# A change to a kernel

A Trainium2 kernel in raw Bass. Each change is traced through the code before it is run; then its result is given, and at the end why.

## The inputs

From the reference program:

~~~python
kernel_name = 'mk_gps_d2_gnn_r16_a26f34'
~~~

The reference program's inputs, by name, type and shape:

~~~text
x: float32 [3125, 256]
src: int32 [100000]
dst: int32 [100000]
edge_weight: float32 [100000]
L0_gnn_W_self: float32 [256, 256]
L0_gnn_W_neighbor: float32 [256, 256]
L0_gnn_bias: float32 [256]
L0_mix_W_qkv: float32 [256, 768]
L0_mix_b_qkv: float32 [768]
L0_mix_W_out: float32 [256, 256]
L0_mix_b_out: float32 [256]
L0_ffn_W1: float32 [256, 1024]
L0_ffn_b1: float32 [1024]
L0_ffn_Wg: float32 [1024, 8]
L0_ffn_bg: float32 [8]
L0_ffn_Wd: float32 [8, 1024, 256]
L0_ffn_bd: float32 [8, 256]
L1_gnn_weight: float32 [256, 256]
L1_gnn_bias: float32 [256]
L1_mix_Wq: float32 [256, 256]
L1_mix_bq: float32 [256]
L1_mix_Wk: float32 [256, 256]
L1_mix_bk: float32 [256]
L1_mix_Wv: float32 [256, 256]
L1_mix_bv: float32 [256]
L1_mix_Wo: float32 [256, 256]
L1_mix_bo: float32 [256]
L1_mix_W1: float32 [256, 1024]
L1_mix_b1: float32 [1024]
L1_mix_W2: float32 [1024, 256]
L1_mix_b2: float32 [256]
L1_mix_ln1_g: float32 [256]
L1_mix_ln1_b: float32 [256]
L1_mix_ln2_g: float32 [256]
L1_mix_ln2_b: float32 [256]
L1_ffn_Wg: float32 [256, 8]
L1_ffn_bg: float32 [8]
L1_ffn_W1: float32 [8, 256, 512]
L1_ffn_b1: float32 [8, 512]
L1_ffn_W2: float32 [8, 512, 256]
L1_ffn_b2: float32 [8, 256]
~~~

## The kernel

This version passes the check below. Parts that the changes do not touch are left out, as marked.

~~~python
import math
from contextlib import ExitStack
import concourse.bass as bass
from concourse import mybir
F32 = mybir.dt.float32
BF16 = mybir.dt.bfloat16
I32 = mybir.dt.int32
ALU = mybir.AluOpType
ACT = mybir.ActivationFunctionType
AX = mybir.AxisListType
N, E, D = 3125, 100000, 256
B = 125
NB = N // B
NT = E // B
KC = D // 128
GS, GR = 6, 6
CH = GS * GR
NTP = NT + CH
MAXCH = -(-NT // CH)
TR, TC = 100, NT // 100
# ... lines 21 to 27 left out
G = 5
NS = NB // G
HALVES = ((0, 3 * B), (3 * B, G * B))
PT = 2 * B
# ... lines 32 to 38 stand in the diff
    eng.wait_ge(sem, n)
    eng.sem_clear(sem)
class Chain:
    def __init__(self, eng, sem):
        self.eng, self.sem, self.n = eng, sem, 0
    def __call__(self, ins):
        ins.then_inc(self.sem, 1)
        self.n += 1
        self.eng.wait_ge(self.sem, self.n)
    def restart(self):
        if self.n:
            self.eng.sem_clear(self.sem)
        self.n = 0
def program(nc, a, out):
    ctx = ExitStack()
    with ctx:
        def sb(name, shape, dt=F32):
            return ctx.enter_context(nc.sbuf_tensor(name, shape, dt))
        def sem(name):
            return ctx.enter_context(nc.semaphore(name))
        def pair(name):
            return [sem(name + "0"), sem(name + "1")]
        banks = [ctx.enter_context(nc.psum_tensor(f"bank{i}", [128, 512], F32)) for i in range(8)]
        ps_agg, ps_kv = banks[0], banks[7]
        ps_t, ps_h, ps_y = banks[1:3], banks[3:5], banks[5:7]
# ... lines 64 to 69 left out
        rows_x = nc.dram_tensor("rows_x", (N, D), F32).ap()
        sorted_in = nc.dram_tensor("sorted_in", (E0 * CAP, D), F32).ap()
        sorted_out = nc.dram_tensor("sorted_out", (ALLP * PT, D), F32).ap()
        tile_min = nc.dram_tensor("tile_min", (TR, TC), F32).ap()
        tile_max = nc.dram_tensor("tile_max", (TR, TC), F32).ap()
        block_lo = nc.dram_tensor("block_lo", (NB, 1), I32).ap()
        block_n = nc.dram_tensor("block_n", (NB, 1), I32).ap()
# ... lines 77 to 90 left out
        src_i = sb("src_i", [B, NTP], I32)
        lo_tab = sb("lo_tab", [1, NB], I32)
        n_tab = sb("n_tab", [1, NB], I32)
        cum_tab = sb("cum_tab", [1, NB + 1], I32)
        cum_f = sb("cum_f", [1, NB + 1])
        n_f = sb("n_f", [1, NB])
        idx_cur = sb("idx_cur", [B, CH], I32)
        dst_cur = sb("dst_cur", [B, CH])
        w_cur = sb("w_cur", [B, CH])
        xg = sb("xg", [B, CH, D + 1])
        oh = sb("oh", [B, CH, B])
        inv_out = sb("inv_out", [B, NB])
        pos_f = sb("pos_f", [B, 2, NB])
        pos_up = sb("pos_up", [B, 2, NB])
        pos_out = sb("pos_out", [B, 2, NB])
        pos_tab = sb("pos_tab", [B, 2, NB], I32)
        pos_cur = sb("pos_cur", [B, 2, G], I32)
        pos_get = sb("pos_get", [B, 2, G], I32)
        p_tab = sb("p_tab", [B, NB])
        p_cur = sb("p_cur", [B, G])
        cnt = sb("cnt", [B, E0])
        count = sb("count", [B, E0])
        pair_msk = sb("pair_msk", [B, E0, MAXP])
# ... lines 114 to 116 left out
        before_tab = sb("before_tab", [1, E0], I32)
        tail_tab = sb("tail_tab", [1, E0], I32)
        pair_tab = sb("pair_tab", [1, E0], I32)
# ... lines 120 to 143 left out
        def cut(at, n, parts=B):
            return arena[0:parts, at:at + n]
        row_a = cut(0, 2560).rearrange("p (i n) -> p i n", i=G)
        row_b = cut(2560, 3840).rearrange("p (i n) -> p i n", i=G)
        x1, y, f_out = (cut(n, 1280).rearrange("p (i n) -> p i n", i=G) for n in (6400, 7680, 8960))
        x_in = cut(8960, PT // B * D).rearrange("p (i n) -> p i n", i=2)
        y_out = cut(8960 + PT // B * D, PT // B * D).rearrange("p (i n) -> p i n", i=2)
        t4 = cut(10240, 2500, 128).rearrange("p (k n) -> p k n", k=4)
        ht = cut(12740, 5000, 128).rearrange("p (j n) -> p j n", j=8)
        ek = cut(12740, 2560).rearrange("p (i n) -> p i n", i=G)
# ... lines 154 to 159 stand in the diff
        agg_s = sb("agg_s", [B, G, D + 1])
        kvf = cut(17740, 512, 128)
# ... lines 162 to 170 left out
        blk, blk_i = sb("blk", [NB, 3]), sb("blk_i", [NB, 2], I32)
        st4 = sb("st4", [128, KC, 2])[:, :, :]
        st2 = sb("st2", [128, 2])
        def scratch(rows, at, n):
# ... lines 175 to 184 stand in the diff
        l_x, l_edge, l_w0, l_wh, l_l1, l_c, l_b1 = (
            sem(n) for n in ("x_loaded", "edges_loaded", "w_mix0_loaded", "w_hid0_loaded", "w_layer1_loaded",
                             "w_c_loaded", "b1_loaded"))
        const_full, edge_f_full, edge_ps_full, edge_ps_free = (
            sem(n) for n in ("consts_made", "edges_as_float", "edge_turn_full", "edge_turn_free"))
        minmax_full, minmax_stored, minmax_loaded, tile_iota, scratch_free, tabs_full = (
            sem(n) for n in ("tile_range_made", "tile_range_stored", "tile_range_loaded", "tile_numbers_made",
                             "edge_rows_free", "edge_tables_made"))
        blk_full, blk_stored, blk_loaded, cum_full = (
            sem(n) for n in ("block_range_made", "block_range_stored", "block_range_loaded", "chunk_sums_made"))
        feat0_full, feat0_stored = sem("feat0_made"), sem("feat0_stored")
        deg_full, deg_free, deg_ps_full = pair("degree_onehot_full"), pair("degree_onehot_free"), sem("degree_counted")
        xg_clear, w_prep, w_prep_ps, w_prep2, setup_done = (
            sem(n) for n in ("gather_buffer_clear", "w_prep", "w_prep_ps", "w_prep2", "setup_done"))
        xg_full = [sem(f"rows_full{k}") for k in range(GR)]
        xg_free = [sem(f"rows_free{k}") for k in range(GR)]
        oh_full, oh_free, idx_full = sem("onehot_full"), sem("onehot_free"), sem("indices_full")
        agg_full, agg_free = sem("agg_ps_full"), sem("agg_ps_free")
        t_act, t_free = pair("turned_ps_full"), pair("turned_ps_free")
        h_act, h_dve, h_free = pair("hidden_ps_full"), pair("proj_ps_full"), pair("hidden_ps_free")
        y_dve, y_free = pair("y_ps_full"), pair("y_ps_free")
        ps_full = sem("ps_stage_full")
        t_full = sem("turned_full")
        v_full = sem("vector_stage_full")
        ht_full = pair("hidden_full")
        act_in, act_out = sem("act_in"), sem("act_out")
        sums_full = sem("sums_over_nodes_full")
        k4_full, k4_used = sem("key4_full"), sem("keys_used")
        aggt_free, aggs_ready, aggs_in = sem("agg_rows_stored"), sem("step_aggs_stored"), sem("step_aggs_loaded")
        w_full, w_free = pair("expert_w_full"), pair("expert_w_free")
        xa_in, xa_used = sem("x_rows_loaded"), sem("x_rows_used")
        rowa_full, rowa_free, rowa_in, rowa_used = (
            sem(n) for n in ("row_a_full", "row_a_stored", "row_a_loaded", "row_a_used"))
        rowb_full, rowb_free, rowb_in, rowb_used = (
# ... lines 219 to 226 stand in the diff
            sem(n) for n in ("sorted_rows_loaded", "sorted_rows_used", "results_full", "results_out"))
        fout_full, fout_free = sem("f_out_full"), sem("f_out_stored")
        loop_a_done, loop_b_done, feat1_done = sem("loop_a_done"), sem("loop_b_done"), sem("feat1_done")
        dve_s, act_s = sem("vector_steps"), sem("scalar_steps")
        def rows(ap, s):
            return ap[ds(s * (G * B), G * B), :].rearrange("(i p) d -> p i d", p=B)
        def wview(w):
            return w.rearrange("(c p) n -> p c n", p=128)
# ... lines 235 to 240 stand in the diff
        def flat(ap):
            return ap.rearrange("p a d -> p (a d)")
# ... lines 243 to 245 left out
        def _(sp):
            for s in (rowa_free, rowb_free, fout_free, rowx_free, yout_free, aggt_free):
                sp.sem_inc(s, 16)
            sp.sem_inc(xin_free, 1)
            def sorted_rows(layer):
                sp.wait_ge(routes_full, layer + 1)
                sp.wait_ge(rowx_free, 16)
                sp.wait_ge(scattered, 16 * NB * (1, 3)[layer])
                for e in range(E0):
                    tail = sp.value_load(tail_tab[0:1, e:e + 1], min_val=CAP * e, max_val=CAP * e + N)
                    for i in range(PT // B):
                        sp.dma_start(sorted_in[ds(tail + B * i, B), :], zeros[:, :]).then_inc(tails_stored, 16)
                sp.wait_ge(tails_stored, 16 * E0 * (PT // B) * (layer + 1))
                for e in range(E0):
                    n = sp.value_load(pair_tab[0:1, e:e + 1], min_val=1, max_val=MAXP)
# ... lines 261 to 266 stand in the diff
            sp.dma_start(wqkvs[:, :, 0:3 * D], wview(a["L0_mix_W_qkv"])).then_inc(l_w0, 16)
            sp.dma_start(wqkvs[:, :, 3 * D:4 * D], wview(a["L0_gnn_W_self"])).then_inc(l_w0, 16)
# ... lines 269 to 303 left out
            with sp.Fori(0, NS) as s:
                take(sp, xa_used)
                sp.dma_start(x1, rows(a["x"], s)).then_inc(xa_in, 16)
                sp.dma_start(y, rows(feat0, s)).then_inc(xa_in, 16)
                take(sp, rowa_full)
                sp.dma_start(rows(rows_a, s), row_a).then_inc(rowa_free, 16)
            take(sp, loop_a_done)
            sp.dma_start(b1_col[:, :], a["L0_ffn_b1"].rearrange("(j p) -> p j", p=128)).then_inc(l_b1, 16)
            with sp.Fori(0, NS) as s:
                take(sp, rowa_used)
                sp.dma_start(row_a, rows(rows_a, s)).then_inc(rowa_in, 16)
                take(sp, aggs_ready)
                sp.dma_start(agg_s[:, :, 0:D], rows(agg_rows0, s)).then_inc(rowa_in, 16)
                take(sp, rowx_full)
                sp.dma_start(rows(rows_x, s), x1).then_inc(rowx_free, 16)
            sorted_rows(0)
            with sp.Fori(0, NS) as s:
                take(sp, rowx_used)
                sp.dma_start(x1, rows(rows_x, s)).then_inc(rowx_in, 16)
                take(sp, rowb_full)
                sp.dma_start(rows(rows_b, s), row_b).then_inc(rowb_free, 16)
                take(sp, fout_full)
                sp.dma_start(rows(feat1, s), f_out).then_inc(fout_free, 16)
# ... lines 327 to 337 left out
            with sp.Fori(0, NS) as s:
                take(sp, rowb_used)
                sp.dma_start(row_b, rows(rows_b, s)).then_inc(rowb_in, 16)
                take(sp, rowx_full)
                sp.dma_start(rows(rows_x, s), x1).then_inc(rowx_free, 16)
            with sp.Fori(0, NS) as s:
                take(sp, rowx_used)
                take(sp, rowx_free, 16)
                sp.dma_start(x1, rows(rows_x, s)).then_inc(aggs_in, 16)
                take(sp, aggs_ready)
                sp.dma_start(agg_s[:, :, :], rows(agg_rows1, s)).then_inc(aggs_in, 16)
# ... lines 349 to 360 stand in the diff
            for i, n in enumerate(("dst", "src")):
                pool.dma_start(e_i32[i], a[n].rearrange("(q n) -> q n", q=TR)).then_inc(l_edge, 16)
# ... lines 363 to 369 left out
            pool.iota(region[:, :], [[CAP, E0]], base=0, channel_multiplier=0, allow_small_or_imprecise_dtypes=True)
            pool.iota(pair_at[:, :], [[PT, MAXP]], base=0, channel_multiplier=0, allow_small_or_imprecise_dtypes=True)
# ... lines 372 to 376 left out
            pool.memset(dst_f[:, NT:], -1.0)
            pool.memset(w_f[:, NT:], 0.0)
            chain(pool.memset(src_i[:, NT:], 0))
            chain.restart()
            pool.sem_inc(const_full, 1)
            take(pool, scratch_free)
            pool.iota(t_iot, [[1, NT]], base=0, channel_multiplier=0,
                      allow_small_or_imprecise_dtypes=True).then_inc(tile_iota, 1)
            take(pool, xg_clear)
            chain(pool.memset(xg[:, :, D:D + 1], 1.0))
            chain.restart()
            pool.wait_ge(feat0_stored, 80)
            pool.wait_ge(blk_loaded, 32)
            def gather(b, feat):
                n = pool.value_load(n_tab[0:1, ds(b, 1)], min_val=1, max_val=MAXCH)
                lo = pool.value_load(lo_tab[0:1, ds(b, 1)], min_val=0, max_val=NT - 1)
                with pool.Fori(0, n) as c:
                    t0 = nc.s_assert_within(pool.snap(lo + c * CH), 0, NT - 1,
                                            skip_runtime_bounds_check_because="a block's chunks start inside its span")
                    for k in range(GR):
                        take(pool, xg_free[k])
                        pool.tensor_copy(idx_cur[:, GS * k:GS * k + GS],
                                         src_i[:, ds(t0 + GS * k, GS)]).then_inc(idx_full, 1)
                        take(pool, idx_full)
                        for s in range(GS * k, GS * k + GS):
                            pool.indirect_dma_start(
                                xg[:, s, 0:D], None, feat,
                                bass.IndirectOffsetOnAxis(ap=idx_cur[:, s:s + 1], axis=0)).then_inc(xg_full[k], 16)
# ... lines 405 to 415 left out
            def scatter(n):
                take(pool, pos_full)
                for k in range(n):
                    for i in range(G):
# ... lines 420 to 427 stand in the diff
                for k, dst in enumerate(dsts):
# ... lines 429 to 435 stand in the diff
                expert_w(0, e)
            with pool.Fori(0, NS - 2) as s:
                with pool.Fori(0, AB) as i:
                    gather(s * AB + AA * NS + i, feat0)
                scatter(1)
            with pool.Fori(AA * NS + AB * (NS - 2), NB) as b:
                gather(b, feat0)
            scatter(1)
            scatter(1)
            for e in range(2, E0):
# ... lines 446 to 452 stand in the diff
            with pool.Fori(0, AB * NS + 1) as b:
                gather(b, feat1)
            with pool.Fori(AB * NS + 1, NB) as b:
                gather(b, feat1)
                scatter(2)
            scatter(2)
# ... lines 459 to 466 stand in the diff
                return pe.matmul(o, w, r, start=first, stop=last, skip_group_check=not check)
            def zero(ps, cols, start, stop):
                return mm(ps[:, 0:cols], zero_w[:, :], zero_r[:, 0:cols], start, stop, False)
            def turn(ps, at, src, n=B):
                return pe.transpose(ps[:, at:at + n], src, ident[0:n, 0:n])
            def turn_rows(*srcs):
                for i in range(G):
                    take(pe, t_free[i % 2])
                    for n, src in enumerate(srcs):
                        for c in range(KC):
                            last = turn(ps_t[i % 2], B * (KC * n + c), src[:, i, 128 * c:128 * c + 128])
                    last.then_inc(t_act[i % 2], 1)
            def turned(i):
                pe.wait_ge(t_full, i + 1)
                if i == G - 1:
                    pe.sem_clear(t_full)
            def at(k, i):
                return t4[:, k, B * i:B * i + B]
            pe.wait_ge(const_full, 1)
            for s in xg_free + [oh_free, agg_free] + t_free + h_free + y_free:
# ... lines 487 to 499 left out
            for r in range(KC):
                for c in range(KC):
                    last = turn(ps_y[0], 128 * (KC * r + c), wqkvs[:, r, 2 * D + 128 * c:2 * D + 128 * c + 128], 128)
# ... lines 503 to 508 left out
            for c in range(KC):
                last = mm(ps_t[0][0:B, 0:D], bv_rows[:, c, :], wo[:, c, :], c == 0, c == KC - 1)
            last.then_inc(w_prep_ps, 1)
            take(pe, setup_done)
            def aggregate(b, cols, before):
                first = pe.value_load(cum_tab[0:1, ds(b, 1)], min_val=0, max_val=MAXCH * NB)
                n = pe.value_load(n_tab[0:1, ds(b, 1)], min_val=1, max_val=MAXCH)
                take(pe, agg_free)
                zero(ps_agg, cols, True, False)
                with pe.Fori(0, n) as c:
                    take(pe, oh_full)
                    landed = pe.snap((before + first + c + 1) * (16 * GS))
                    for k in range(GR):
                        pe.wait_ge(xg_full[k], landed)
                        for s in range(GS * k, GS * k + GS):
                            last = mm(ps_agg[0:B, 0:cols], oh[:, s, :], xg[:, s, 0:cols], False, False, False)
# ... lines 525 to 527 left out
            def degrees():
                for j in range(2):
                    take(pe, deg_full[j])
                    for t in range(DT):
                        last = mm(ps_kv[0:B, 0:NB], oh_lo[j][:, t, :], oh_hi[j][:, t, :], False, False, False)
                    last.then_inc(deg_free[j], 1)
            def hidden(w, slot, k0=0):
                for j in range(w.shape[2] // 128):
                    for half, (lo, hi) in enumerate(HALVES):
                        take(pe, h_free[half])
                        for c in range(KC):
                            last = mm(ps_h[half][:, 0:hi - lo], w[:, c, 128 * j:128 * j + 128], t4[:, c, lo:hi],
                                      c == 0, c == KC - 1)
                        last.then_inc(h_act[half], 1)
            def gates(lhs, n):
                take(pe, t_free[0])
                for i in range(G):
                    for j in range(n):
                        last = mm(ps_t[0][0:B, 8 * i:8 * i + 8], lhs(j, i), wg[:, j, :], j == 0, j == n - 1)
                last.then_inc(ps_full, 1)
            def ranks():
                take(pe, v_full)
                take(pe, t_free[0])
                for i in range(G):
                    o = ps_t[0][0:B, E0 * i:E0 * i + E0]
# ... lines 553 to 555 left out
                for i in range(G):
# ... lines 557 to 573 stand in the diff
                            for c in range(KC):
# ... lines 575 to 580 stand in the diff
                            for j in range(n):
# ... lines 582 to 587 stand in the diff
            with pe.Fori(0, NS) as s:
# ... lines 589 to 603 left out
                take(pe, t_free[0])
                for c in range(KC):
                    for i in range(G):
                        last = mm(ps_t[0][:, c:c + 1], ek[:, i, D + 128 * c:D + 128 * c + 128], ones[0:B, 0:1],
                                  i == 0, i == G - 1)
                last.then_inc(ps_full, 1)
                for i in range(G):
                    for c in range(KC):
                        last = mm(ps_kv[:, D * c:D * c + D], ek[:, i, 128 * c:128 * c + 128], f_out[:, i, :],
# ... lines 613 to 618 left out
            for r in range(KC):
                for c in range(KC):
                    last = turn(ps_y[0], 128 * (KC * r + c), kvf[:, D * r + 128 * c:D * r + 128 * c + 128], 128)
# ... lines 622 to 632 left out
            def layer0(s, more):
# ... lines 634 to 640 stand in the diff
                    turned(i)
                    take(pe, y_free[i % 2])
# ... lines 643 to 649 stand in the diff
                    turned(i)
# ... lines 651 to 660 stand in the diff
                for i in range(G):
# ... lines 662 to 676 left out
            with pe.Fori(0, NS - 2) as s:
                layer0(s, AB)
            layer0(NS - 2, AB - 1)
# ... lines 680 to 683 left out
            with pe.Fori(0, NS):
# ... lines 685 to 687 left out
            pe.wait_ge(l_c, 16 * 14)
# ... lines 689 to 694 stand in the diff
                    turned(i)
                    take(pe, h_free[i % 2])
# ... lines 697 to 703 stand in the diff
                    turned(i)
                    take(pe, y_free[i % 2])
# ... lines 706 to 725 stand in the diff
                for i in range(G):
# ... lines 727 to 739 left out
            with pe.Fori(0, NS) as s:
                mixer(s)
            with pe.Fori(AB * NS, NB - 2) as b:
# ... lines 743 to 747 left out
        def _(act):
            chain = Chain(act, act_s)
            def copy_turned(n):
                for i in range(G):
                    take(act, t_act[i % 2])
                    chain(act.activation(t4[:, 0:n, B * i:B * i + B],
                                         ps_t[i % 2][:, 0:n * B].rearrange("p (k n) -> p k n", k=n), ACT.Copy))
                    act.sem_inc(t_free[i % 2], 1)
                    act.sem_inc(t_full, 1)
                chain.restart()
# ... lines 758 to 763 left out
            def units(slot, n, b, func):
# ... lines 765 to 772 left out
                act.sem_inc(ht_full[slot // 4], 1)
                chain.restart()
            def keep_aggregate(b, ap):
# ... lines 776 to 778 left out
                chain(act.activation(agg_t[:, 0:cols], ps_agg[0:B, 0:cols], ACT.Copy))
                act.sem_inc(agg_free, 1)
                act.dma_start(ap[ds(b * B, B), :], agg_t[:, 0:cols]).then_inc(aggt_free, 16)
                chain.restart()
            def step_ready():
                take(act, aggt_free, 16)
# ... lines 785 to 810 stand in the diff
                        act.dma_start(sorted_out[ds(pair * PT, PT), :].rearrange("(i p) d -> p i d", p=B),
                                      y_out).then_inc(yout_free, 16)
                        chain.restart()
            root(rs_all[:, :])
            with act.Fori(0, NS) as s:
                copy_turned(2)
# ... lines 817 to 827 left out
                chain.restart()
# ... lines 829 to 832 left out
            step_ready()
            root(st2[:, 0:2])
            act.wait_ge(l_b1, 16)
            def layer0(s, more):
# ... lines 837 to 851 stand in the diff
                copy_turned(2)
                exp(ek[:, :, :])
            with act.Fori(0, NS - 2) as s:
                layer0(s, AB)
            layer0(NS - 2, AB - 1)
# ... lines 857 to 859 left out
            with act.Fori(0, NS):
                project1()
            act.wait_ge(l_c, 16 * 14)
            act.wait_ge(l_l1, 16 * 7)
# ... lines 864 to 879 stand in the diff
                exp(row_a[:, :, D:2 * D])
# ... lines 881 to 883 left out
                if more:
                    step_ready()
                copy_turned(2)
            with act.Fori(0, NS) as s:
                mixer(s)
            step_ready()
            with act.Fori(AB * NS, NB - 2) as b:
# ... lines 891 to 895 left out
        def _(dve):
# ... lines 897 to 931 left out
            with dve.Fori(0, NS) as s:
                for i in range(G):
                    last = dve.bn_stats(bn6[:, i, :], flat(x_big[:, ds(s * G + i, 1), :]))
# ... lines 935 to 938 left out
                chain(dve.tensor_copy(mv_all[:, ds(s * G, G), :], mv[:, :, :]))
                chain.restart()
# ... lines 941 to 943 left out
            chain.restart()
            with dve.Fori(0, NB) as b:
                ts(flat(x_big[:, ds(b, 1), :]), flat(x_big[:, ds(b, 1), :]), flat(mv_all[:, ds(b, 1), 0:1]),
# ... lines 947 to 1048 left out
            with dve.Fori(0, NS) as s:
# ... lines 1050 to 1084 left out
                dve.sem_inc(t_free[0], 1)
# ... lines 1086 to 1112 left out
            chain(ts(src_hi, src_hi, big, -big, ALU.add, ALU.add))
            chain(stt(out=src_lo, in0=src_hi, scalar=-float(B), in1=src_lo, op0=ALU.mult, op1=ALU.add))
            for j in range(2):
                dve.sem_inc(deg_free[j], 1)
            chain.restart()
            def degrees(t0):
                for j in range(2):
                    take(dve, deg_free[j])
                    for o, dig, n in ((oh_lo[j], src_lo, B), (oh_hi[j], src_hi, NB)):
                        last = tt(o, iota[:, 0:n].unsqueeze(1).to_broadcast([B, DT, n]),
                                  dig[:, ds(t0 + j * DT, DT)].unsqueeze(2).to_broadcast([B, DT, n]), ALU.is_equal)
                    last.then_inc(deg_full[j], 1)
            def positions(s, masks):
                take(dve, ps_full)
                pr = ps_t[0][0:B, 0:E0 * G].rearrange("p (i e) -> p i e", i=G)
                chain(tt(lg[:, :, :], pr, cnt[:, :].unsqueeze(1).to_broadcast([B, G, E0]), ALU.add))
                chain(tt(cnt[:, :], cnt[:, :], ps_t[0][0:B, E0 * G:E0 * G + E0], ALU.add))
                dve.sem_inc(t_free[0], 1)
# ... lines 1131 to 1135 left out
                chain(dve.tensor_copy(pos_f[:, 0:n, ds(s * G, G)], st[:, 4:4 + n, :]))
                dve.sem_inc(pos_full, 1)
            def routes(n):
# ... lines 1139 to 1152 left out
                chain(ts(shift[:, 1:E0], pairs_f[:, 0:E0 - 1], float(PT), -float(CAP), ALU.mult, ALU.add))
# ... lines 1154 to 1160 left out
                chain(dve.tensor_copy(pos_tab[:, 0:n, :], pos_out[:, 0:n, :]))
            def experts(layer):
                for e in range(E0):
                    trips = dve.value_load(pair_tab[0:1, e:e + 1], min_val=1, max_val=MAXP)
                    dve.wait_ge(w_full[e % 2], loads(layer, e))
                    chain.restart()
                    with dve.Fori(0, trips):
# ... lines 1168 to 1176 left out
                        chain.restart()
                    dve.sem_inc(w_free[e % 2], 1)
# ... lines 1179 to 1202 stand in the diff
                dve.sem_inc(t_free[0], 1)
                chain(dve.tensor_reduce(st[:, 1, :], lg[:, :, :], AX.X, ALU.max))
# ... lines 1205 to 1212 left out
                chain(tt(lu[:, :, :], lt[:, :, :], gate[:, :, :], ALU.mult))
                chain(dve.tensor_reduce(st[:, 0, :], lu[:, :, :], AX.X, ALU.add))
# ... lines 1215 to 1222 stand in the diff
                dve.tensor_copy(p_cur[:, 0:1], ones[0:B, 0:1])
            def project1(s):
                landed = dve.snap((s + 1) * (16 * G))
                take(dve, rowx_in, 16)
# ... lines 1227 to 1238 stand in the diff
                take(dve, fout_free, 16)
                iv = inv_out[:, ds(s * G, G)].unsqueeze(2).to_broadcast([B, G, D])
                chain(tt(f_out, row_b[:, :, D:2 * D], iv, ALU.mult))
                dve.sem_inc(fout_full, 1)
                dve.memset(v1[:, :, :, 128:129], 1.0)
                for i in range(G):
                    take(dve, h_dve[i % 2])
                    tt(row_a[:, i, :], ps_h[i % 2][0:B, :], bias1[:, 0:512], ALU.add).then_inc(h_free[i % 2], 1)
# ... lines 1247 to 1253 left out
                chain(ts(ek, row_a, 0.0, None, ALU.min))
                dve.sem_inc(act_in, 1)
                take(dve, act_out)
                chain(stt(out=row_b[:, :, 2 * D:3 * D], in0=row_a[:, :, 0:D], scalar=0.0, in1=ek[:, :, 0:D],
                          op0=ALU.max, op1=ALU.add))
                dve.sem_inc(rowb_full, 1)
                chain(stt(out=ek[:, :, 0:D], in0=row_a[:, :, D:2 * D], scalar=0.0, in1=ek[:, :, D:2 * D],
# ... lines 1261 to 1263 left out
                chain.restart()
            with dve.Fori(0, NS - 2) as s:
                layer0(s, AB)
            layer0(NS - 2, AB - 1)
# ... lines 1268 to 1271 left out
            chain(dve.reciprocal(inv_out[:, :], inv_out[:, :]))
            routes(1)
# ... lines 1274 to 1280 stand in the diff
            take(dve, fout_free, 16)
            dve.sem_inc(feat1_done, 1)
            dve.sem_inc(loop_b_done, 1)
            dve.sem_inc(rowb_used, 1)
            dve.sem_inc(fout_free, 16)
# ... lines 1286 to 1292 left out
            chain.restart()
            dve.wait_ge(l_c, 16 * 14)
# ... lines 1295 to 1303 stand in the diff
                    chain(ts(lt[:, i, :].rearrange("p (c h) -> p c h", c=KC), num[:, :, 128:132], 1e-6, None, ALU.add))
                    chain(dve.reciprocal(lt[:, i, :], lt[:, i, :]))
# ... lines 1306 to 1313 left out
                dve.sem_inc(v_full, 1)
                hots(1)
# ... lines 1316 to 1324 stand in the diff
                norm(y, y, bc[:, 5, :], bc[:, 6, :])
                chain(tt(x1, y, row_b[:, :, 0:D], ALU.add))
                dve.sem_inc(rowx_full, 1)
                dve.sem_inc(rowb_used, 1)
                chain.restart()
            def graph(s, aggs):
# ... lines 1331 to 1338 left out
                each(lambda i: tt(row_a[:, i, 0:D], ps_y[i % 2][0:B, 0:D], bc[:, 0, :], ALU.add), y_dve, y_free)
                chain(ts(row_a[:, :, D:2 * D], row_a[:, :, 0:D], 0.0, None, ALU.min))
# ... lines 1341 to 1344 left out
                chain(stt(out=row_a[:, :, 0:D], in0=row_a[:, :, 0:D], scalar=0.0, in1=row_a[:, :, D:2 * D],
                          op0=ALU.max, op1=ALU.add))
                chain(stt(out=x1, in0=row_a[:, :, 0:D], scalar=-1.0, in1=x1, op0=ALU.add, op1=ALU.add))
                dve.sem_inc(rowx_full, 1)
                landed = s * (32 * G) + 16 * NB
                dve.wait_ge(scattered, landed if isinstance(s, int) else dve.snap(landed))
                dve.tensor_copy(p_cur[:, 0:1], ones[0:B, 0:1])
                norm(y, x1)
                dve.sem_inc(v_full, 1)
                dve.sem_inc(rowx_used, 1)
                take(dve, ps_full)
                pg = ps_t[0][0:B, 0:8 * G].rearrange("p (i e) -> p i e", i=G)
                chain(tt(lg[:, :, :], pg, bg_bc[:, :].unsqueeze(1).to_broadcast([B, G, 8]), ALU.add))
                dve.sem_inc(t_free[0], 1)
# ... lines 1359 to 1364 left out
                chain.restart()
            with dve.Fori(0, NS) as s:
                mixer(s)
            dve.sem_inc(rowx_used, 1)
            with dve.Fori(0, NS - 2) as s:
                graph(s, (s + AB * NS,))
            graph(NS - 2, (NB - 2, NB - 1))
            graph(NS - 1, ())
# ... lines 1373 to 1389 stand in the diff
L1_mix_b1 L1_mix_W2 L1_mix_b2 L1_mix_ln1_g L1_mix_ln1_b L1_mix_ln2_g L1_mix_ln2_b L1_ffn_Wg L1_ffn_bg
L1_ffn_W1 L1_ffn_b1 L1_ffn_W2 L1_ffn_b2""".split()
# ... lines 1392 to 1405 left out
~~~

## The check

Each version is built for the chip and then run in the instruction-level simulator with its race detector on. The run must end, and the outputs must be finite and agree with the reference within bounds. A version can fail by a data race, a semaphore race, a deadlock, NaN or inf, wrong values, a read of memory that it has not written, or a refusal by the build. The simulator fills memory that was never written with NaN and refuses most reads of bytes that still belong to an earlier tile.

## Change 1, to the kernel above

~~~diff
--- before.py
+++ after.py
@@ -32,7 +32,7 @@
 MAXP = -(-N // PT)
 CAP = N + PT
 ALLP = 2 * N // PT + E0
-DT = 16
+DT = 20
 AA, AB = 2, 4
 ds = bass.ds
 def take(eng, sem, n=1):
@@ -154,6 +154,8 @@
         v1 = cut(15300, G * 258).rearrange("p (i c n) -> p i c n", i=G, c=2)
         t4f = cut(12740, 512, 128)
         bv_rows = cut(13252, 250, 128).rearrange("p (c n) -> p c n", c=2)
+        sums = [(x1, y, row_a[:, :, 0:D], f_out),
+                tuple(xg[:, G * k:G * k + G, 0:D] for k in range(4))]
         x_big = cut(0, 6400).rearrange("p (b d) -> p b d", b=NB)
         agg_t = sb("agg_t", [B, D + 1])
         b_tmp = agg_t[:, 0:D]
@@ -175,10 +177,10 @@
             return xg[0:rows, at:at + n, :].rearrange("p a b -> p (a b)")
         e_i32 = [scratch(TR, 4 * i, 4)[:, 0:TC * B].bitcast(I32) for i in range(2)]
         e_f32 = [scratch(TR, 8 + 4 * i, 4)[:, 0:TC * B] for i in range(3)]
-        src_hi, src_lo = cut(2560, NT), cut(2560 + NT, NT)
-        oh_lo = [cut(2560 + 2 * NT + i * (DT * B // 2), DT * B // 2).bitcast(BF16)
+        src_hi, src_lo = cut(8960, NT), cut(2560, NT)
+        oh_lo = [cut(2560 + NT + i * (DT * B // 2), DT * B // 2).bitcast(BF16)
                  .rearrange("p (t l) -> p t l", t=DT) for i in range(2)]
-        oh_hi = [cut(8960 + i * (DT * NB // 2), DT * NB // 2).bitcast(BF16)
+        oh_hi = [cut(18300 + i * (DT * NB // 2), DT * NB // 2).bitcast(BF16)
                  .rearrange("p (t l) -> p t l", t=DT) for i in range(2)]
         range_t = scratch(NB, 0, 16)
         t_min, t_max, t_msk, t_val, t_iot = (range_t[:, NT * i:NT * i + NT] for i in range(5))
@@ -219,8 +221,9 @@
             sem(n) for n in ("row_b_full", "row_b_stored", "row_b_loaded", "row_b_used"))
         rowx_full, rowx_free, rowx_in, rowx_used = (
             sem(n) for n in ("resid_full", "resid_stored", "resid_loaded", "resid_used"))
-        pos_full, scattered, got, got_used = (
-            sem(n) for n in ("positions_made", "rows_scattered", "results_gathered", "results_used"))
+        pos_full, scattered = sem("positions_made"), sem("rows_scattered")
+        got, got_used, sum_in = pair("results_gathered"), pair("results_used"), pair("sum_rows_loaded")
+        sum_full, sum_free = pair("sum_full"), pair("sum_stored")
         routes_full, tails_stored, sorted_done, out_filled = (
             sem(n) for n in ("routes_made", "tails_stored", "results_stored", "results_filled"))
         xin_full, xin_free, yout_full, yout_free = (
@@ -235,6 +238,8 @@
         def row(v, p=B):
             return v.partition_broadcast(p)
         def pair_rows(ap, e, t):
+            if isinstance(t, int):
+                return ap[t * PT + e * CAP:t * PT + e * CAP + PT, :].rearrange("(i p) d -> p i d", p=B)
             return ap[ds(t * PT + e * CAP, PT), :].rearrange("(i p) d -> p i d", p=B)
         def loads(layer, e):
             return 16 * (2, 3)[layer] * (e // 2 + 1) + 16 * 2 * (E0 // 2) * layer
@@ -261,6 +266,8 @@
                     with sp.Fori(0, n) as t:
                         take(sp, xin_free)
                         sp.dma_start(x_in, pair_rows(sorted_in, e, t)).then_inc(xin_full, 16)
+                take(sp, xin_free)
+                sp.dma_start(x_in, pair_rows(sorted_in, 0, 0)).then_inc(xin_full, 16)
             xv = a["x"].rearrange("(b p) d -> p b d", p=B)
             for i in range(5):
                 sp.dma_start(x_big[:, 5 * i:5 * i + 5, :], xv[:, 5 * i:5 * i + 5, :]).then_inc(l_x, 16)
@@ -349,12 +356,23 @@
                 take(sp, rowx_full)
                 sp.dma_start(rows(rows_x, s), x1).then_inc(rowx_free, 16)
             sorted_rows(1)
-            with sp.Fori(0, NS) as s:
-                take(sp, rowx_used)
-                sp.dma_start(x1, rows(rows_x, s)).then_inc(rowx_in, 16)
-                take(sp, fout_full)
-                sp.dma_start(rows(out, s), f_out).then_inc(fout_free, 16)
-            sp.wait_ge(fout_free, 16)
+            def sum_step(s, j):
+                if not (isinstance(s, int) and s < 2):
+                    take(sp, sum_full[j])
+                    sp.dma_start(rows(out, s - 2), sums[j][3]).then_inc(sum_free[j], 16)
+                sp.dma_start(sums[j][0], rows(rows_x, s)).then_inc(sum_in[j], 16)
+            take(sp, rowx_used)
+            for j in range(2):
+                sum_step(j, j)
+            with sp.Fori(1, NS // 2) as p:
+                for j in range(2):
+                    sum_step(p * 2 + j, j)
+            sum_step(NS - 1, 0)
+            for j, s in ((1, NS - 2), (0, NS - 1)):
+                take(sp, sum_full[j])
+                sp.dma_start(rows(out, s), sums[j][3]).then_inc(sum_free[j], 16)
+            for j in range(2):
+                sp.wait_ge(sum_free[j], 16)
         @block.gpsimd
         def _(pool):
             chain = Chain(pool, idx_full)
@@ -420,8 +438,8 @@
                         pool.indirect_dma_start(
                             sorted_in, bass.IndirectOffsetOnAxis(ap=pos_cur[:, k, i:i + 1], axis=0),
                             y[:, i, :], None).then_inc(scattered, 16)
-            def collect(s, dsts):
-                take(pool, got_used)
+            def collect(s, j, dsts):
+                take(pool, got_used[j])
                 n = len(dsts)
                 chain(pool.tensor_copy(pos_get[:, 0:n, :], pos_tab[:, 0:n, ds(s * G, G)]))
                 chain.restart()
@@ -429,7 +447,7 @@
                     for i in range(G):
                         pool.indirect_dma_start(
                             dst[:, i, :], None, sorted_out,
-                            bass.IndirectOffsetOnAxis(ap=pos_get[:, k, i:i + 1], axis=0)).then_inc(got, 16)
+                            bass.IndirectOffsetOnAxis(ap=pos_get[:, k, i:i + 1], axis=0)).then_inc(got[j], 16)
             with pool.Fori(0, AA * NS) as b:
                 gather(b, feat0)
             for e in range(2):
@@ -446,7 +464,7 @@
                 expert_w(0, e)
             take(pool, sorted_done)
             with pool.Fori(0, NS) as s:
-                collect(s, (y,))
+                collect(s, 0, (y,))
             for e in range(2):
                 expert_w(1, e)
             take(pool, feat1_done)
@@ -459,8 +477,10 @@
             for e in range(2, E1):
                 expert_w(1, e)
             take(pool, sorted_done)
-            with pool.Fori(0, NS) as s:
-                collect(s, (y, row_a[:, :, 0:D]))
+            with pool.Fori(0, NS // 2) as p:
+                for j in range(2):
+                    collect(p * 2 + j, j, sums[j][1:3])
+            collect(NS - 1, 0, sums[0][1:3])
         @block.tensor
         def _(pe):
             def mm(o, w, r, first, last, check=True):
@@ -557,17 +577,19 @@
                     last = mm(ps_t[0][0:B, E0 * G:E0 * G + E0], ones[0:B, :], gate[:, i, :], i == 0, i == G - 1)
                 last.then_inc(ps_full, 1)
             def experts(layer, w1, w2, n):
+                def turn_pair():
+                    take(pe, xin_full, 16)
+                    take(pe, t_free[0])
+                    for c in range(KC):
+                        for i in range(2):
+                            last = turn(ps_t[0], PT * c + B * i, x_in[:, i, 128 * c:128 * c + 128])
+                    last.then_inc(t_act[0], 1)
                 pe.wait_ge(routes_full, layer + 1)
+                turn_pair()
                 for e in range(E0):
                     trips = pe.value_load(pair_tab[0:1, e:e + 1], min_val=1, max_val=MAXP)
                     pe.wait_ge(w_full[e % 2], loads(layer, e))
                     with pe.Fori(0, trips):
-                        take(pe, xin_full, 16)
-                        take(pe, t_free[0])
-                        for c in range(KC):
-                            for i in range(2):
-                                last = turn(ps_t[0], PT * c + B * i, x_in[:, i, 128 * c:128 * c + 128])
-                        last.then_inc(t_act[0], 1)
                         take(pe, t_full)
                         for j in range(n):
                             take(pe, h_free[j % 2])
@@ -575,6 +597,7 @@
                                 last = mm(ps_h[j % 2][:, 0:PT], w1(e)[:, c, 128 * j:128 * j + 128], t4[:, c, 0:PT],
                                           c == 0, c == KC - 1)
                             last.then_inc(h_act[j % 2], 1)
+                        turn_pair()
                         take(pe, ht_full[0])
                         for i in range(2):
                             take(pe, y_free[i])
@@ -582,6 +605,7 @@
                                 last = mm(ps_y[i][0:B, 0:D], ht[:, j, B * i:B * i + B], w2(e)[:, j, :],
                                           j == 0, j == n - 1)
                             last.then_inc(y_dve[i], 1)
+                take(pe, t_full)
             take(pe, cum_full)
             zero(ps_kv, 512, True, False)
             zero(ps_agg, 2, True, True)
@@ -634,7 +658,9 @@
                 def agg(i):
                     if i < more:
                         aggregate(s * AB + AA * NS + i, D, 0)
-                    degrees()
+                    if more:
+                        degrees()
+                agg(0)
                 take(pe, v_full)
                 turn_rows(agg_s, row_a[:, :, D:2 * D])
                 for i in range(G):
@@ -643,7 +669,7 @@
                     for k, w in enumerate((wn, wn, kvo, kvo)):
                         last = mm(ps_y[i % 2][0:B, 0:D], at(k, i), w[:, k % 2, :], k == 0, k == 3)
                     last.then_inc(y_dve[i % 2], 1)
-                agg(0)
+                agg(1)
                 take(pe, v_full)
                 turn_rows(y)
                 for i in range(G):
@@ -651,10 +677,11 @@
                 hidden(w_h, 0)
                 take(pe, ht_full[0])
                 gates(lambda j, i: ht[:, j, B * i:B * i + B], J0)
-                agg(1)
+                agg(2)
                 ranks()
-                for i in range(2, G):
-                    agg(i)
+                agg(3)
+                if more:
+                    degrees()
             def project1():
                 take(pe, v_full)
                 turn_rows(row_b[:, :, D:2 * D])
@@ -689,6 +716,7 @@
             def mixer(s):
                 def agg(i):
                     aggregate(s * AB + i, D + 1, total)
+                agg(0)
                 take(pe, v_full)
                 turn_rows(row_b[:, :, 2 * D:3 * D])
                 for i in range(G):
@@ -697,7 +725,7 @@
                     for c in range(KC):
                         last = mm(ps_h[i % 2][0:B, 132 * c:132 * c + 132], at(c, i), kvd[:, c, :], True, True)
                     last.then_inc(h_dve[i % 2], 1)
-                agg(0)
+                agg(1)
                 take(pe, v_full)
                 turn_rows(y)
                 for i in range(G):
@@ -706,20 +734,19 @@
                     for c in range(KC):
                         last = mm(ps_y[i % 2][0:B, 0:D], at(c, i), wo[:, c, :], c == 0, c == 1)
                     last.then_inc(y_dve[i % 2], 1)
-                agg(1)
+                agg(2)
                 take(pe, v_full)
                 turn_rows(x1)
                 for i in range(G):
                     turned(i)
                 hidden(w_h, 0)
-                agg(2)
+                agg(3)
                 take(pe, ht_full[0])
                 for i in range(G):
                     take(pe, y_free[i % 2])
                     for j in range(JF):
                         last = mm(ps_y[i % 2][0:B, 0:D], ht[:, j, B * i:B * i + B], w2m[:, j, :], j == 0, j == JF - 1)
                     last.then_inc(y_dve[i % 2], 1)
-                agg(3)
             def graph(aggs):
                 take(pe, v_full)
                 turn_rows(agg_s)
@@ -785,26 +812,30 @@
                 act.sem_inc(aggt_free, 16)
                 act.sem_inc(aggs_ready, 1)
             def experts(layer, n, b):
+                def copy_pair():
+                    take(act, t_act[0])
+                    act.sem_inc(xin_free, 1)
+                    chain(act.activation(t4[:, 0:KC, 0:PT], ps_t[0][:, 0:KC * PT].rearrange("p (k n) -> p k n", k=KC),
+                                         ACT.Copy))
+                    act.sem_inc(t_free[0], 1)
+                    act.sem_inc(t_full, 1)
                 act.wait_ge(routes_full, layer + 1)
                 act.wait_ge(out_filled, 16 * (ALLP // 3))
+                copy_pair()
+                chain.restart()
                 for e in range(E0):
                     trips = act.value_load(pair_tab[0:1, e:e + 1], min_val=1, max_val=MAXP)
                     first = act.value_load(before_tab[0:1, e:e + 1], min_val=e, max_val=ALLP - E0 + e)
                     with act.Fori(0, trips) as t:
-                        take(act, t_act[0])
-                        act.sem_inc(xin_free, 1)
-                        chain(act.activation(t4[:, 0:KC, 0:PT], ps_t[0][:, 0:KC * PT].rearrange("p (k n) -> p k n", k=KC),
-                                             ACT.Copy))
-                        act.sem_inc(t_free[0], 1)
-                        act.sem_inc(t_full, 1)
                         for j in range(n):
                             take(act, h_act[j % 2])
                             last = act.activation(ht[:, j, 0:PT], ps_h[j % 2][:, 0:PT], ACT.Gelu, bias=b(e, j))
                             if j < n - 1:
                                 last.then_inc(h_free[j % 2], 1)
                         chain(last)
+                        act.sem_inc(ht_full[0], 1)
                         act.sem_inc(h_free[(n - 1) % 2], 1)
-                        act.sem_inc(ht_full[0], 1)
+                        copy_pair()
                         take(act, yout_full)
                         pair = nc.s_assert_within(act.snap(first + t), 0, ALLP - 1,
                                                   skip_runtime_bounds_check_because="ALLP pairs hold all rows")
@@ -837,15 +868,18 @@
                 def agg(i):
                     if i < more:
                         keep_aggregate(s * AB + AA * NS + i, agg_rows0)
+                agg(0)
                 copy_turned(4)
-                agg(0)
                 root(sd[:, :])
+                agg(1)
+                if more == AB:
+                    step_ready()
                 copy_turned(2)
                 units(0, J0, lambda j: b1_col[:, j:j + 1], ACT.Gelu)
                 exp(lt[:, :, :])
-                for i in range(1, AB):
-                    agg(i)
-                if more:
+                agg(2)
+                agg(3)
+                if 0 < more < AB:
                     step_ready()
             def project1():
                 root(sd[:, :])
@@ -864,16 +898,16 @@
             def mixer(s):
                 def agg(i):
                     keep_aggregate(s * AB + i, agg_rows1)
-                copy_turned(2)
                 agg(0)
                 copy_turned(2)
                 agg(1)
+                copy_turned(2)
                 root(sd[:, :])
+                agg(2)
                 copy_turned(2)
                 units(0, JF, lambda j: b1_col[:, j:j + 1], ACT.Relu)
-                agg(2)
+                agg(3)
                 root(sd[:, :])
-                agg(3)
             def graph(aggs, more):
                 root(sd[:, :])
                 copy_turned(2)
@@ -1179,24 +1213,26 @@
                 take(dve, yout_free, 16)
                 dve.sem_inc(yout_free, 16)
                 dve.sem_inc(sorted_done, 1)
-                dve.sem_inc(got_used, 1)
+                dve.sem_inc(got_used[0], 1)
                 dve.sem_inc(rowx_used, 1)
             def layer0(s, more):
                 def hots(i):
                     if i < more:
                         onehots(s * AB + AA * NS + i, True)
-                    degrees(s * (NT // NS) + i * (2 * DT))
+                    if more:
+                        degrees(s * (10 * DT) + i * (2 * DT))
+                hots(0)
                 take(dve, rowa_in, 32)
                 dve.sem_inc(v_full, 1)
-                hots(0)
                 take(dve, rowx_free, 16)
                 each(lambda i: tt(x1[:, i, :], ps_y[i % 2][0:B, 0:D], row_a[:, i, 0:D], ALU.add), y_dve, y_free)
                 dve.sem_inc(rowx_full, 1)
                 if not isinstance(s, int) or s < NS - 1:
                     dve.sem_inc(rowa_used, 1)
+                hots(1)
                 norm(y, x1)
                 dve.sem_inc(v_full, 1)
-                hots(1)
+                hots(2)
                 take(dve, ps_full)
                 pg = ps_t[0][0:B, 0:8 * G].rearrange("p (i e) -> p i e", i=G)
                 chain(tt(lg[:, :, :], pg, bg_bc[:, :].unsqueeze(1).to_broadcast([B, G, 8]), ALU.add))
@@ -1215,8 +1251,9 @@
                 chain(dve.tensor_copy(p_tab[:, ds(s * G, G)], st[:, 0, :]))
                 chain(dve.tensor_copy(lu[:, :, :], gate[:, :, :]))
                 positions(s, (lu[:, :, :],))
-                for i in range(2, G):
-                    hots(i)
+                hots(3)
+                if more:
+                    degrees(s * (10 * DT) + 4 * (2 * DT))
                 chain.restart()
                 landed = (s + 1) * (16 * G)
                 dve.wait_ge(scattered, landed if isinstance(s, int) else dve.snap(landed))
@@ -1227,12 +1264,12 @@
                 take(dve, rowb_free, 16)
                 x2 = row_b[:, :, 0:D]
                 chain(dve.tensor_copy(p_cur[:, :], p_tab[:, ds(s * G, G)]))
-                dve.wait_ge(got, landed)
+                dve.wait_ge(got[0], landed)
                 for i in range(G):
                     last = stt(out=x2[:, i, :], in0=y[:, i, :], scalar=p_cur[:, i:i + 1], in1=x1[:, i, :],
                                op0=ALU.mult, op1=ALU.add)
                 chain(last)
-                dve.sem_inc(got_used, 1)
+                dve.sem_inc(got_used[0], 1)
                 dve.sem_inc(rowx_used, 1)
                 norm(row_b[:, :, D:2 * D], x2)
                 dve.sem_inc(v_full, 1)
@@ -1274,7 +1311,7 @@
             experts(0)
             with dve.Fori(0, NS) as s:
                 project1(s)
-            take(dve, got_used)
+            take(dve, got_used[0])
             take(dve, rowx_used)
             take(dve, sums_full)
             take(dve, rowb_free, 16)
@@ -1295,9 +1332,9 @@
             def mixer(s):
                 def hots(i):
                     onehots(s * AB + i, False)
+                hots(0)
                 take(dve, rowb_in, 16)
                 dve.sem_inc(v_full, 1)
-                hots(0)
                 for i in range(G):
                     take(dve, h_dve[i % 2])
                     num = ps_h[i % 2][0:B, 0:264].rearrange("p (c n) -> p c n", c=KC)
@@ -1316,9 +1353,9 @@
                 take(dve, rowx_free, 16)
                 each(lambda i: tt(x1[:, i, :], ps_y[i % 2][0:B, 0:D], row_b[:, i, D:2 * D], ALU.add), y_dve, y_free)
                 chain(tt(x1, x1, across(bc[:, 1, :]), ALU.add))
+                hots(2)
                 norm(x1, x1, bc[:, 3, :], bc[:, 4, :])
                 dve.sem_inc(v_full, 1)
-                hots(2)
                 hots(3)
                 each(lambda i: tt(y[:, i, :], ps_y[i % 2][0:B, 0:D], x1[:, i, :], ALU.add), y_dve, y_free)
                 chain(tt(y, y, across(bc[:, 2, :]), ALU.add))
@@ -1373,17 +1410,26 @@
             take(dve, rowx_used)
             routes(2)
             experts(1)
-            with dve.Fori(0, NS) as s:
-                landed = dve.snap((s + 1) * (32 * G) + 16 * NB)
-                take(dve, rowx_in, 16)
-                take(dve, fout_free, 16)
-                dve.wait_ge(got, landed)
-                chain(tt(f_out, x1, y, ALU.add))
-                chain(tt(f_out, f_out, row_a[:, :, 0:D], ALU.add))
-                dve.sem_inc(fout_full, 1)
-                dve.sem_inc(got_used, 1)
-                dve.sem_inc(rowx_used, 1)
+            dve.sem_inc(got_used[1], 1)
+            def sum_step(p, j, first, last):
+                resid, one, two, o = sums[j]
+                take(dve, sum_in[j], 16)
+                if not first:
+                    take(dve, sum_free[j], 16)
+                landed = (p + 1) * (32 * G) + (16 * NB if j == 0 else 0)
+                dve.wait_ge(got[j], landed if isinstance(p, int) else dve.snap(landed))
+                chain(tt(o, resid, one, ALU.add))
+                chain(tt(o, o, two, ALU.add))
+                dve.sem_inc(sum_full[j], 1)
+                if not last:
+                    dve.sem_inc(got_used[j], 1)
                 chain.restart()
+            for j in range(2):
+                sum_step(0, j, True, False)
+            with dve.Fori(1, NS // 2) as p:
+                for j in range(2):
+                    sum_step(p, j, False, False)
+            sum_step(NS // 2, 0, False, True)
 _NAMES = """x src dst edge_weight L0_gnn_W_self L0_gnn_W_neighbor L0_gnn_bias L0_mix_W_qkv L0_mix_b_qkv
 L0_mix_W_out L0_mix_b_out L0_ffn_W1 L0_ffn_b1 L0_ffn_Wg L0_ffn_bg L0_ffn_Wd L0_ffn_bd L1_gnn_weight
 L1_gnn_bias L1_mix_Wq L1_mix_bq L1_mix_Wk L1_mix_bk L1_mix_Wv L1_mix_bv L1_mix_Wo L1_mix_bo L1_mix_W1
~~~

### Trace

1. Hunks in order.
- DT goes from 16 to 20.
- `sums` is new. Set 0 is x1, y, row_a and f_out; set 1 is xg slots 0-19.
- src_hi moves to 8960, src_lo to 2560, oh_lo behind src_lo, and oh_hi to 18300.
- `got` and `got_used` become pairs; `sum_in`, `sum_full` and `sum_free` are new pairs.
- `pair_rows` accepts an int.
- SP gains an extra x_in load per layer and a two-set final loop.
- Pool: `collect` takes a set index j.
- PE: experts turn the next pair early; `agg` calls move in layer0 and mixer, and `degrees` becomes conditional.
- ACT: `copy_pair` moves; aggregates and `step_ready` move.
- DVE: `hots` calls move, `got` is indexed, and the final sum is double-buffered.

2. Degrees counts. NT = 100000/125 = 800, and one call covers 2*20 = 40 columns. Steps 0-3 have `more` nonzero. Each makes four calls in `hots` and one after, so 20 calls cover 800 columns. Step s starts at 200s, and the last call starts at 600+160 = 760. PE makes the same five calls in the same order. Step 3 has more=3: agg(3) skips the aggregate but keeps degrees on both engines. The counts agree.

3. Arena. src_lo is 2560-3360. oh_lo is 3360-4610 and 4610-5860, below x1 at 6400. src_hi is 8960-9760, inside f_out and under x_in and y_out, with t4 starting at 10240. layer0 as printed does not use f_out or row_b. x_in loads follow routes_full, which DVE raises after its own reads of src_hi. oh_hi ends at 18800; kvf ends at 18252. The arena's length and the first writer of src_hi stand in omitted lines, so no finding rests there.

4. Experts pipeline with T trips. SP loads T+1 times, PE turns T+1 times, ACT copies T+1 times, and PE takes t_full T+1 times. xin_free starts at 1, gains T+1 and loses T+1, so 1 is left for the next layer. The extra load reads `ap[0:250]` of region 0, which the 250-row zero tail guarantees is written.
- Can copy_pair overwrite t4 while hidden still reads it? ACT has taken h_act for every j first, so no.
- Can the next trip's Gelu overwrite ht while the y matmuls read it? It waits for `h_act[0]` of a matmul issued after those y matmuls. The Trainium skill's TensorE page says MATMULs start and complete in program order, so this closes.
- ps_t[0] is returned by t_free. t_full cannot reach 2, because the next turn follows PE's take.
- f_out writes after the layer follow y_dve of the last trip, whose matmuls come after the last turn of x_in.

5. layer0 order, for deadlock. PE: agg0, turn, y, agg1, turn y, hidden, gates, agg2, ranks, agg3. ACT: agg0, copy, root, agg1, copy, units, exp, agg2, agg3. DVE: hots0, x1, hots1, norm, hots2, softmax, positions, hots3.
- ACT's root waits for DVE's norm, behind hots1. PE's agg1 needs only agg_free from ACT's agg0, so it drains the one-hots.
- PE's agg3 needs agg_free from agg2, after exp; exp follows DVE's softmax input behind hots2, which PE's agg2 drains.
- Pool gathers all blocks of a step before its scatter. No cycle appears.

6. Early step_ready. After agg1 of step s, 10+4s+2 blocks are stored; step s+1 reads blocks below 5s+10. For s=2 that is 20 against 20, enough. At s=3, all 25 are done. Can aggs_ready be raised twice before SP clears it? copy_turned(4) of step s follows rowa_in, which follows SP's take, so no.

7. Mixer. PE agg(1) waits for hots(1), which DVE issues after raising v_full and before needing y_dve. ACT's root follows its agg(1); DVE's norm follows hots(2), which PE's agg(2) consumes using agg_free from agg(1). Mixer closes.

8. Final sums, SP and DVE. NS//2 = 2. DVE runs (0,0), (0,1), (1,0), (1,1), (2,0). got[0] holds 5*80 = 400 after layer 0, and set 0 waits for 560, 720 and 880; set 1 waits for 160 and 320. Stores of steps 0 and 2 are consumed by DVE on sum_free[0], and step 4 is SP's last wait; set 1 stores steps 1 and 3. Reloading sums[j][0] follows sum_full[j]. xg is dead by then: SP stands behind routes_full, which follows the last aggregate through ACT, the agg_s load and graph.

9. Final sums, Pool. `collect` starts with `take(pool, got_used[j])`, then `pool.tensor_copy(pos_get[:, 0:n, :], ...)`, then ten indirect DMAs with `ap=pos_get[:, k, i:i + 1]`. The destinations and semaphores became two sets; pos_get is still one `[B, 2, G]` tensor. What keeps collect(1,1) from rewriting it while collect(0,0) still reads its offsets?

10. Before, got_used came from DVE after `wait_ge(got, landed)`, so all ten gathers had landed before the copy. Now `dve.sem_inc(got_used[1], 1)` is raised straight after experts(1). Pool issues the ten DMAs of step 0, takes got_used[1] at once and copies step 1's positions over the same 10 columns. Nothing waits on got[0]. `chain` orders the copy against the DMAs after it, not those before it.

11. Does Pool's queue close this? On the GPSIMD page of the Trainium skill, consecutive Pool instructions are not a barrier between the Q7 cores, and descriptors are generated by a pair of those cores. The other cores may therefore start the copy in their partitions while that pair still reads the offsets. The same pattern recurs at collect(2,0), where got_used[0] says nothing about collect(1,1). By contrast, gather rewrites idx_cur only after xg_free[k], behind the DMAs' completion.

12. Weighing. Counts, deadlock order and buffer lifetimes close where the lines are printed. The write of pos_get against the previous collect's offset reads has no semaphore between them. The forecast is a data race on pos_get in layer 1's collection. A pass remains possible if the detector treats offset reads as finished in Pool order.

Verdict before the run: it fails with a data race (chance of passing: 39 in 100).

### Result

The version failed with a data race.

~~~text
RaceCondition: Single-core race (core 0)
WRITE(pos_get) without proper synchronization with prior op READ(pos_get) that updates results_gathered0 to 416, but this WRITE only waited on results_gathered0 >= 400.
Prior Instruction I-2436 :  PL DMACopy out=[dt.float32@arena_set+7680:[[19020, 125], [1, 256]]] in=[dt.float32@sorted_out_set:[[256, 8250], [1, 256]], dt.int32@pos_get_set:[[10, 125], [1, 1]], R[Pool_last_index_2434]] queue=qPoolDynamic mode=Copy oob_is_err=True cce_op=AluOpType.bypass single_packet=False ant_dge_precooked=False  update:S[results_gathered0]+=16
Current Instruction I-2466 :  PL TensorCopy out=[dt.int32@pos_get_set:[[10, 125], [1, 10]]] in=[dt.int32@pos_tab_set:R[Pool_tmp_2473][[50, 125], [25, 2], [1, 5]]]  update:S[indices_full]++1
~~~

## Trying a fix

Step 10 found this. The READ is the first DMA of `collect(0, 0, ...)`, taking `results_gathered0` from 400 to 416; the WRITE is the next collect's position copy, let through by `got_used[1]`. The offsets need one half of `pos_get` per set.

~~~diff
--- before.py
+++ after.py
@@ -106,5 +106,5 @@
         pos_tab = sb("pos_tab", [B, 2, NB], I32)
         pos_cur = sb("pos_cur", [B, 2, G], I32)
-        pos_get = sb("pos_get", [B, 2, G], I32)
+        pos_get = sb("pos_get", [B, 4, G], I32)
         p_tab = sb("p_tab", [B, NB])
         p_cur = sb("p_cur", [B, G])
@@ -442,5 +442,5 @@
                 take(pool, got_used[j])
                 n = len(dsts)
-                chain(pool.tensor_copy(pos_get[:, 0:n, :], pos_tab[:, 0:n, ds(s * G, G)]))
+                chain(pool.tensor_copy(pos_get[:, 2 * j:2 * j + n, :], pos_tab[:, 0:n, ds(s * G, G)]))
                 chain.restart()
                 for k, dst in enumerate(dsts):
@@ -448,5 +448,5 @@
                         pool.indirect_dma_start(
                             dst[:, i, :], None, sorted_out,
-                            bass.IndirectOffsetOnAxis(ap=pos_get[:, k, i:i + 1], axis=0)).then_inc(got[j], 16)
+                            bass.IndirectOffsetOnAxis(ap=pos_get[:, 2 * j + k, i:i + 1], axis=0)).then_inc(got[j], 16)
             with pool.Fori(0, AA * NS) as b:
                 gather(b, feat0)
~~~

Each half is rewritten only behind `got_used[j]`, which DVE raises after `wait_ge(got[j], landed)` has counted that set's ten gathers; layer 0 uses half 0 alone. The tensor grows by 40 bytes per partition, and the total stands in omitted lines. A later fault in the final sum could have been hidden, but its semaphore counts close on recount, so a pass is likely. Chance of passing: 85 in 100.

The patched version passed the check.

The patched version passed, so both halves fit and the check found no later fault in the final sum; it was not run on a chip. The patch cures the fault and keeps both sets overlapping. Two phrases in the forecast need correcting: "raises after `wait_ge(got[j], landed)`" is untrue of the first credits, `got_used[0]` at the end of `experts` and `got_used[1]` just after `experts(1)`, which are safe because in layer 0 half 0 has no reader yet, and in layer 1 half 1 has no reader yet and DVE has already waited for layer 0's gathers; "ten gathers" are five in layer 0, with `(y,)`.

## Why change 1 failed

The deciding rule is the message's: a compute instruction's rewrite of a buffer needs a wait or an explicit drain that covers, directly or through other waits, the completion of the DMA that reads it. Before the change, the single `got_used` followed `wait_ge(got, landed)`, which supplied it. A chip may be harmed too, by inference: the Trainium skill's GPSIMD page lets a core start the next Pool instruction while others still work, and two cores generate the descriptors, so offsets may be overwritten early.

The trace in hindsight. The forecast was right. Steps 9 and 10 decided it, naming the tensor, both `collect` calls and the early `got_used[1]`. Step 12's doubt is settled: the detector does not treat offset reads as finished in Pool order.

Step 3 left the arena length open; the message's row of 19020 covers the end at 18800. Its other doubt, the first writer of `src_hi`, still lies in left-out lines, though the patched version keeps that layout and passed. Step 11's recurrence at `collect(2, 0)` goes with the split as well.

To carry over. When a loop is double-buffered by splitting its semaphores per set, list every buffer the loop body touches, including index tiles read by indirect DMAs, and check that the credit that admits the next rewrite, or some other ordering before it, covers the previous readers.
